# A change to a kernel

A Trainium2 kernel in raw Bass. Each change is traced through the code before it is run; then its result is given, and at the end why.

## The inputs

From the reference program:

~~~python
kernel_name = 'mk_gps_d1_gnn_r8_c9d666'
~~~

The reference program's inputs, by name, type and shape:

~~~text
x: float32 [6250, 256]
src: int32 [106250]
dst: int32 [106250]
edge_attr_194: float32 [106250, 194]
L0_gnn_Wq1: float32 [256, 256]
L0_gnn_bq1: float32 [256]
L0_gnn_Wk1: float32 [256, 256]
L0_gnn_bk1: float32 [256]
L0_gnn_Wv1: float32 [256, 256]
L0_gnn_bv1: float32 [256]
L0_gnn_We1: float32 [194, 256]
L0_gnn_Ws1: float32 [256, 256]
L0_gnn_bs1: float32 [256]
L0_gnn_Wq2: float32 [256, 256]
L0_gnn_bq2: float32 [256]
L0_gnn_Wk2: float32 [256, 256]
L0_gnn_bk2: float32 [256]
L0_gnn_Wv2: float32 [256, 256]
L0_gnn_bv2: float32 [256]
L0_gnn_We2: float32 [194, 256]
L0_gnn_Ws2: float32 [256, 256]
L0_gnn_bs2: float32 [256]
L0_mix_W_qkv: float32 [256, 384]
L0_mix_W_out: float32 [128, 256]
L0_mix_b_out: float32 [256]
L0_ffn_gamma: float32 [256]
L0_ffn_beta: float32 [256]
L0_ffn_Wr: float32 [256, 8]
L0_ffn_br: float32 [8]
L0_ffn_W1: float32 [8, 256, 512]
L0_ffn_b1: float32 [8, 512]
L0_ffn_W2: float32 [8, 512, 256]
L0_ffn_b2: float32 [8, 256]
~~~

## The kernel

This version passes the check below. Parts that the changes do not touch are left out, as marked.

~~~python
from contextlib import ExitStack
import concourse.bass as bass
from concourse import mybir
P = 128
D = 256
H = 4
C = D // H
ED = 194
EK = ED // 2
EP = 112
MH = 128
MC = 32
EX = 8
HID = 512
EPS = 1e-5
FEW = 255.0
# ... lines 17 to 23 stand in the diff
I32 = mybir.dt.int32
U8 = mybir.dt.uint8
U32 = mybir.dt.uint32
ALU = mybir.AluOpType
ACT = mybir.ActivationFunctionType
AX = mybir.AxisListType.X
class Record:
    pass
def sizes(n_nodes, n_edges):
    z = Record()
    z.N, z.E = n_nodes, n_edges
    z.NB = -(-n_nodes // P)
    z.NT = -(-n_edges // P)
    z.NT += -(z.NT + z.NB - 1) % 40
    z.NS = z.NT + z.NB - 1
    z.NSP = -(-z.NS // P) * P
    z.U = z.NSP // P
    z.G = z.NSP // 32
    z.NE = -(-(2 * z.NB + EX - 1) // 6) * 6
    z.UB = max(d for d in range(1, 8) if z.NB % d == 0)
    return z
class Stage:
    def __init__(self, nc, name):
        self.nc, self.name, self.ctx, self.sems = nc, name, ExitStack(), []
    def __enter__(self):
        return self
    def __exit__(self, *a):
        self.ctx.close()
        if self.sems:
            self.nc.clear_and_free_semaphores(self.sems)
            self.nc.all_engine_barrier()
    def sb(self, name, shape, dt=F32):
        return self.ctx.enter_context(self.nc.sbuf_tensor(f"{self.name}_{name}", shape, dt))
    def ps(self, name, shape, dt=F32):
        return self.ctx.enter_context(self.nc.psum_tensor(f"{self.name}_{name}", shape, dt))
    def sem(self, name):
        self.sems.append(self.nc.alloc_semaphore(f"{self.name}_{name}"))
        return self.sems[-1]
    def block(self):
        return self.ctx.enter_context(self.nc.Block())
def table(nc, eng, entries, most):
    return nc.values_load_multi_w_load_instructions(
        entries, engines=[eng.engine], min_val=0, max_val=most,
        skip_runtime_bounds_check_because="plan() makes only tiles, blocks and experts that exist, for any dst in range")[1]
def back(j, ring, unroll):
    return ring if j >= ring else j + unroll - max(k for k in range(unroll) if k % ring == j % ring)
def constants(nc, g):
    with Stage(nc, "const") as st:
        s_iota, s_f = st.sem("s_iota"), st.sem("s_cast")
        pi = st.sb("pi", [P, 1], I32)
        fi = st.sb("fi", [P, P], I32)
        block = st.block()
        @block.gpsimd
        def _(pool):
            nc.gpsimd.iota(pi[:, :], [[0, 1]], base=0, channel_multiplier=1).then_inc(s_iota, 1)
            nc.gpsimd.iota(fi[:, :], [[1, P]], base=0, channel_multiplier=0).then_inc(s_iota, 1)
        @block.vector
        def _(dve):
            dve.wait_ge(s_iota, 2)
            nc.vector.tensor_copy(g.part[:, :], pi[:, :]).then_inc(s_f, 1)
            nc.vector.tensor_copy(g.free[:, :], fi[:, :]).then_inc(s_f, 1)
            dve.wait_ge(s_f, 2)
            nc.vector.tensor_scalar(g.ident[:, :], g.free[:, :], g.part[:, 0:1], None, ALU.is_equal)
            nc.vector.memset(g.ones[:, :], 1.0)
def plan(nc, z, g, src_t, dst_t, dst_first):
    U, NSP, NT = z.U, z.NSP, z.NT
    with Stage(nc, "plan") as st:
        first = st.sb("first", [P, NT], I32)
        fblk = st.sb("fblk", [P, NT], I32)
        iot = st.sb("iot", [P, NT], I32)
        cross = st.sb("cross", [P, NT])
        hit = st.sb("hit", [P, NT])
        sidx = st.sb("sidx", [P, U], I32)
        sval = st.sb("sval", [P, U])
        tS = st.sb("tS", [P, U])
        bS = st.sb("bS", [P, U])
        b128 = st.sb("b128", [P, U])
        tI = st.sb("tI", [P, U], I32)
        bI = st.sb("bI", [P, U], I32)
        srcR = st.sb("srcR", [P, U, P], I32)
# ... lines 104 to 116 left out
        pt = st.ps("pt", [P, 2, 4, P])
# ... lines 118 to 163 left out
        def _(dve):
# ... lines 165 to 209 left out
            link(nc.vector.tensor_scalar(g.oc[:, :], r0[:, 0:z.NS:T], g.part[:, 0:1], C ** -0.5, ALU.is_equal, ALU.mult))
# ... lines 211 to 218 left out
def heads(ap, form):
    return ap.rearrange(form, h=H)
def need(eng, sem, value):
    if not isinstance(value, int) or value > 0:
        eng.wait_ge(sem, value)
# ... lines 224 to 241 left out
def nodes(nc, z, g, layer, a):
    UB, NB, one = z.UB, z.NB, layer == 1
    with Stage(nc, f"nodes{layer}") as st:
# ... lines 245 to 252 left out
        den = st.sb("den", [P, UB, H])
        rden = st.sb("rden", [P, UB, H])
# ... lines 255 to 258 left out
        pj = st.ps("pj", [P, 2, 4 * D])
        pT = st.ps("pT", [P, 2, 2 * D])
        pm = st.ps("pm", [P, 2, 4, P])
# ... lines 262 to 272 left out
        LAG = min(2, UB)
# ... lines 274 to 294 left out
        def _(act):
# ... lines 296 to 310 left out
            def keep_mix(i, j):
                b = i * UB + j
                act.wait_ge(s_pj, b + 1)
                nc.scalar.activation(g.kTm[:, bass.ds(b * P, P)], pm[:, j % 2, 0, :], ACT.Copy)
                nc.scalar.activation(g.vm[:, bass.ds(b * P, P)], pm[:, j % 2, 1, :], ACT.Copy).then_inc(s_evm, 1)
# ... lines 316 to 351 left out
        def _(pe):
# ... lines 353 to 360 left out
            def body(i):
                transpose(i, 0)
                for j in range(UB):
# ... lines 364 to 368 left out
                    if one:
                        need(pe, s_evm, b - back(j, 2, UB) + 1)
                        for n in range(2):
                            for c in range(2):
# ... lines 373 to 375 left out
                                nc.tensor.matmul(pm[:, j % 2, n, :], l, r, start=(c == 0), stop=(c == 1))
# ... lines 377 to 383 left out
        def _(dve):
# ... lines 385 to 408 left out
            def divided(i, j):
                need(dve, s_xn, i * UB + j - UB + 1)
                nc.vector.tensor_tensor(hs[:, j, :].rearrange("p (h c) -> p h c", h=H),
                                        heads(g.acc[:, bass.ds(i * UB + j, 1), :], "p o (h k) -> p (o h) k")[:, :, 0:C],
                                        rden[:, j, :].unsqueeze(2).to_broadcast([P, H, C]), ALU.mult).then_inc(s_h1, 1)
# ... lines 414 to 453 left out
def mix(nc, z, g, a):
    UB, NB, N = z.UB, z.NB, z.N
    with Stage(nc, "mix") as st:
# ... lines 457 to 479 left out
        pe_ = st.ps("pe_", [P, 2, 4, P])
        pc = st.ps("pc", [P, 4, P])
        pg = st.ps("pg", [P, 3, 2 * D])
        po = st.ps("po", [P, 2, 2 * D])
# ... lines 484 to 572 left out
            nc.vector.memset(zero[:, :], 0.0).then_inc(s_z, 1)
            if N < NB * P:
                nc.vector.memset(g.kTm[:, N:NB * P], -FAR)
            nc.vector.tensor_reduce(nmax[:, :], g.kTm[:, 0:N], AX, ALU.max, negate=True).then_inc(s_nm, 1)
            n = [0]
            def link(ins):
                n[0] += 1
                ins.then_inc(s_c, 1)
                dve.wait_ge(s_c, n[0])
            dve.wait_ge(s_io, 2)
            link(nc.vector.tensor_scalar(hrow[:, :], hrow[:, :], 5, None, ALU.arith_shift_right))
            link(nc.vector.tensor_scalar(hcol[:, :], hcol[:, :], 5, None, ALU.arith_shift_right))
            link(nc.vector.tensor_copy(rowf[:, :], hrow[:, 0:1]))
            link(nc.vector.tensor_copy(colf[:, :], hcol[:, :]))
            link(nc.vector.tensor_scalar(mask[:, :], colf[:, :], rowf[:, 0:1], MC ** -0.5, ALU.is_equal, ALU.mult))
            def body(i):
                for j in range(UB):
                    b = i * UB + j
                    dve.wait_ge(s_tr, b + 1)
                    need(dve, s_ctx, b - UB + 1)
                    nc.vector.tensor_copy(ek[:, j, :], pe_[:, j % 2, 0, :]).then_inc(s_ek, 1)
            turns(dve, NB // UB, body)
            dve.wait_ge(s_ctx, NB + 1)
            dve.wait_ge(s_eb, NB)
            link(nc.vector.tensor_reduce(esum[:, :], es[:, :], AX, ALU.add))
            link(nc.vector.reciprocal(rsum[:, :], esum[:, :]))
            nc.vector.scalar_tensor_tensor(out=ctxm[:, :], in0=pc[:, 0, :], scalar=rsum[:, 0:1], in1=mask[:, :],
                                           op0=ALU.mult, op1=ALU.mult).then_inc(s_cm, 1)
            dve.wait_ge(s_ct, 1)
            nc.vector.tensor_copy(ctxT[:, :], pc[:, 1, :]).then_inc(s_ctT, 1)
            dve.wait_ge(s_G, 1)
            nc.vector.tensor_copy(G[:, :], pg[:, 0, 0:D]).then_inc(s_Gs, 1)
            dve.wait_ge(s_M, 2)
            nc.vector.tensor_copy(M[:, :, :], pg[:, 1:3, 0:D]).then_inc(s_Ms, 1)
            dve.wait_ge(s_w, 48)
            def out(i):
                for j in range(UB):
                    b = i * UB + j
                    dve.wait_ge(s_x[j], 32 * i + 32)
                    need(dve, s_st[j], 16 * i)
                    link_x = nc.vector.tensor_tensor(xo[:, j, :], xin[:, j, :], bout[:, :], ALU.add)
                    link_x.then_inc(s_z, 1)
                for j in range(UB):
                    b = i * UB + j
                    dve.wait_ge(s_z, b + 2)
                    dve.wait_ge(s_po, b + 1)
                    nc.vector.tensor_tensor(xo[:, j, :], po[:, j % 2, 0:D], xo[:, j, :], ALU.add).then_inc(s_xo, 1)
            turns(dve, NB // UB, out)
def edges(nc, z, g, layer, a):
    NS, NCH = z.NS, z.NS // T
    with Stage(nc, f"edge{layer}") as st:
        We = st.sb("We", [EP, 2, D])
        ea = st.sb("ea", [EP, HT, 2, P])
        kb = st.sb("kb", [P, 2, HT * P], U8)
        npart = st.sb("npart", [P, 1])
        zero = st.sb("zero", [P, 1])
        oht = st.sb("oht", [P, 2, HT * P])
        ix = st.sb("ix", [P, 2, HT], I32)
        kv = st.sb("kv", [P, HT, 2 * D])
        kj = st.sb("kj", [P, 2, 2, D])
        vj = st.sb("vj", [P, RV, D])
        prod = st.sb("prod", [P, 2, 2, D])
        Lc = st.sb("Lc", [P, 2, H, 32])
        pen = st.sb("pen", [P, 2, 2, P])
        wp = st.sb("wp", [P, 2, 2, T])
        FB = st.sb("FB", [P, 2 * P])
        TT = st.sb("TT", [P, 32])
        X = st.sb("X", [P, 32])
        Y = st.sb("Y", [P, 40])
        R = st.sb("R", [P, 1])
        GX = st.sb("GX", [P, 32])
        GY = st.sb("GY", [P, 32])
        F2 = st.sb("F2", [P, P])
        B2 = st.sb("B2", [P, P])
        Df = st.sb("Df", [P, P])
        dl = st.sb("dl", [P, 1])
        mask4 = st.sb("mask4", [P, H])
        Ym = st.sb("Ym", [P, H])
        fn = st.sb("fn", [P, H])
        ex = st.sb("ex", [P, 2, H, 32])
# ... lines 653 to 661 stand in the diff
        s_pen = [st.sem(f"s_pen{h}") for h in range(2)]
        s_we, s_np, s_far, s_oht, s_ix, s_step, s_spare, s_zero, s_none, s_pe, s_kj, s_vj, s_prod, s_red = (
            st.sem(n) for n in ("s_we", "s_np", "s_far", "s_oht", "s_ix", "s_step", "s_spare", "s_zero", "s_none", "s_pe", "s_kj", "s_vj", "s_prod", "s_red"))
        s_oh, s_w, s_ape, s_acc, s_init = (st.sem(n) for n in ("s_oh", "s_w", "s_ape", "s_acc", "s_init"))
        s_resc, s_vinit, s_off, s_abs = (st.sem(n) for n in ("s_resc", "s_vinit", "s_off", "s_abs"))
        s_mt, s_m, s_D, s_et, s_ex, s_Y = (st.sem(n) for n in ("s_mt", "s_m", "s_D", "s_et", "s_ex", "s_Y"))
        NM = 12
        block = st.block()
        def chunks(eng, chunk, after=2):
            for c in range(PEEL):
                chunk(c, c, c // 2, None, False)
            with eng.Fori(0, (NCH - PEEL) // LOOP) as i:
                kept = None
                for k in range(LOOP):
                    kept = chunk(PEEL + LOOP * i + k, k, PEEL // 2 + LOOP // 2 * i + k // 2, kept, k + 1 < LOOP)
            for c in range(NCH, NCH + after):
                chunk(c, c, c // 2, None, False)
        def main(c):
            return not isinstance(c, int) or c < NCH
        def lagged(c, j):
            return not isinstance(c, int) or 0 <= c * T + j - LAG < NS
        def closed(c):
            return not isinstance(c, int) or 0 < c <= NCH
        @block.sync
        def _(sp):
            sp.dma_start(We[:, :, :], a[f"We{layer}"].rearrange("(c p) n -> p c n", p=EP)).then_inc(s_we, 16)
            def keys(half, h):
                need(sp, s_oht, half - 1)
                sp.sem_inc(s_spare, 1)
                sp.dma_start(kb[:, h, :], g.relD[bass.ds(half * HT, HT), :].rearrange("s e -> (s e)").partition_broadcast(P)).then_inc(s_kb[h], 16)
            keys(0, 0)
            def chunk(c, k0, u, kept, more):
                p = k0 % 2
                for j in range(T):
                    s = c * T + j
                    if j % HT == 0:
                        tiles = table(nc, sp, g.tab[0:1, bass.ds(s, HT)], z.NT - 1)
                    if j == 4:
                        keys(2 * c + 1, 1)
                    if j == 14 and (not isinstance(c, int) or c + 1 < NCH):
                        keys(2 * c + 2, 0)
                    if j == 10:
                        need(sp, s_m, NM * (c - 1) - 1)
                        sp.sem_inc(s_spare, 1)
                        for h in range(H):
                            sp.dma_start(pen[32 * h:32 * h + 32, p, :, :], g.penD[bass.ds(c * T, 32), :, :]).then_inc(s_pen[p], 16)
                        sp.dma_start(wp[:, p, :, :], g.whD[:, bass.ds(c * T, T)].partition_broadcast(P)).then_inc(s_pen[p], 16)
                    need(sp, s_pe, s - HT + 1)
                    sp.dma_start(ea[:, j % HT, :, :].rearrange("p c e -> p (c e)"),
                                 a["ea_t"][bass.ds(tiles[j % HT], 1), :, :].rearrange("o p n -> (o p) n")).then_inc(s_ea[j % HT], 16)
            chunks(sp, chunk, after=0)
        @block.gpsimd
        def _(pool):
            nc.gpsimd.memset(zero[:, :], 0.0).then_inc(s_none, 1)
            nc.gpsimd.memset(g.acc[:, 0:AHEAD, :], 0.0).then_inc(s_zero, 1)
            pool.wait_ge(s_none, 1)
            pool.sem_inc(s_step, 1)
            def chunk(c, k0, u, kept, more):
                p = k0 % 2
                for j in range(T):
                    h = j // HT
                    if j % 4 == 2 and (not isinstance(c, int) or 0 <= c * T + j - 14 < NS):
                        if not main(c):
                            pool.wait_ge(s_vj, NS // 2)
                        pool.wait_ge(s_zero, c * (T // 4) + j // 4 - 2)
                        block = table(nc, pool, g.tab[0:1, bass.ds(z.NSP + c * T + j - 14, 1)], z.NB - 1)[0]
                        nc.gpsimd.tensor_copy(g.acc[:, bass.ds(block + 1, AHEAD - 1), :].rearrange("p b n -> p (b n)"),
                                              zero[:, 0:1].to_broadcast([P, (AHEAD - 1) * A])).then_inc(s_zero, 1)
                    if main(c):
                        if j % HT == 0:
                            need(pool, s_vj, (c - 1) * HT + (h + 1) * (HT // 2))
                            nc.gpsimd.tensor_copy(ix[:, h, :], g.srcS[:, bass.ds(c * T + j, HT)]).then_inc(s_ix, 1)
                            pool.wait_ge(s_ix, 2 * c + h + 1)
                            pool.sem_inc(s_step, 1)
                        if j % 2 == 0:
                            need(pool, s_vj, c * HT + j // 2 - 4)
                            pool.sem_inc(s_step, 1)
                        nc.gpsimd.indirect_dma_start(
                            out=kv[:, j % HT, :], out_offset=None, in_=g.kvD,
                            in_offset=bass.IndirectOffsetOnAxis(ap=ix[:, h, j % HT:j % HT + 1].bitcast(U32), axis=0),
                        ).then_inc(s_kv[j % HT], 16)
            chunks(pool, chunk)
        @block.scalar
        def _(act):
            act.wait_ge(s_np, 1)
            def keyed(half, u, h):
                act.wait_ge(s_kb[h], 16 * u + 16)
                need(act, s_pe, (half - 1) * HT)
                nc.scalar.activation(oht[:, h, :], kb[:, h, :], ACT.Abs, bias=npart[:, 0:1]).then_inc(s_far, 1)
                act.wait_ge(s_far, half + 1)
                nc.scalar.activation(oht[:, h, :], oht[:, h, :], ACT.Relu, bias=g.ones[:, 0:1], scale=-1.0).then_inc(s_oht, 1)
            keyed(0, 0, 0)
            def chunk(c, k0, u, kept, more):
                p = k0 % 2
                for j in range(T):
                    if j == 4 and main(c):
                        keyed(2 * c + 1, c, 1)
                    if j == 14 and (not isinstance(c, int) or c + 1 < NCH):
                        keyed(2 * c + 2, c + 1, 0)
                    if j == 15 and closed(c):
                        act.wait_ge(s_et, c)
                        nc.scalar.activation(ex[:, 1 - p, :, 0:T], ET.rearrange("p (h s) -> p h s", h=H)[:, :, 0:T], ACT.Exp, scale=C ** -0.5)
                        nc.scalar.activation(fn[:, :], FM, ACT.Exp, scale=g.oc[:, bass.ds(c - 1, 1)]).then_inc(s_ex, 1)
                    if lagged(c, j):
                        n = c * T + j - LAG
                        x, slot = (p if j < 16 else 1 - p), (p * T + j + 4) % RV
                        k = (j + 4) % T
                        if j == 16:
                            act.wait_ge(s_ex, c)
                        need(act, s_ape, n - 3)
                        if j % 2 == 0:
                            act.wait_ge(s_vj, c * HT + j // 2 - LAG // 2 + 1)
                        for h in range(H):
                            nc.scalar.activation(w[:, j % 4, h * CA:h * CA + C], vj[:, slot, h * C:(h + 1) * C], ACT.Copy,
                                                 scale=ex[:, x, h, k:k + 1])
                        nc.scalar.activation(w[:, j % 4, :].rearrange("p (h k) -> p h k", h=H)[:, :, C], ex[:, x, :, k], ACT.Copy).then_inc(s_w, 1)
            chunks(act, chunk)
        @block.tensor
        def _(pe):
            pe.wait_ge(s_we, 16)
            pe.wait_ge(s_init, 1)
            def chunk(c, k0, u, kept, more):
                p = k0 % 2
                for j in range(T):
                    s = c * T + j
                    if main(c):
                        pe.wait_ge(s_ea[j % HT], 32 * c + 16 * (j // HT) + 16)
                        need(pe, s_prod, c * HT + j // 2 - 1)
                        for k in range(2):
                            nc.tensor.matmul(ps[:, j % 4, 0:D], ea[:, j % HT, k, :], We[:, k, :], start=(k == 0), stop=(k == 1))
                        block = table(nc, pe, g.tab[0:1, bass.ds(z.NSP + s, 1)], z.NB - 1)[0]
                        if j % HT == 0:
                            pe.wait_ge(s_oht, 2 * c + j // HT + 1)
                        nc.tensor.matmul(ps[:, j % 4, D:2 * D], oht[:, j // HT, (j % HT) * P:(j % HT + 1) * P],
                                         g.q[:, bass.ds(block, 1), 0:D].rearrange("p o d -> p (o d)"), start=True, stop=True).then_inc(s_pe, 1)
                    if closed(c):
                        if j == 5:
                            pe.wait_ge(s_red, c * HT)
                            nc.tensor.transpose(MT, Lc[:, 1 - p, :, :].rearrange("p h s -> p (h s)"), g.ident[:, :]).then_inc(s_mt, 1)
                        if j == 13:
                            pe.wait_ge(s_D, c)
                            pe.wait_ge(s_Y, c)
                            need(pe, s_ex, c - 1)
                            nc.tensor.transpose(ET, Df[:, :], g.ident[:, :])
                            nc.tensor.matmul(FM, g.ones[:, :], Ym[:, :], start=True, stop=True).then_inc(s_et, 1)
                    if lagged(c, j):
                        n = c * T + j - LAG
# ... lines 809 to 817 stand in the diff
            nc.vector.tensor_scalar(npart[:, :], g.part[:, :], -1.0, None, ALU.mult).then_inc(s_np, 1)
            n0 = [0]
            def link(ins):
                n0[0] += 1
                ins.then_inc(s_vinit, 1)
                dve.wait_ge(s_vinit, n0[0])
            link(nc.vector.memset(Lc[:, :, :, :], 0.0))
            link(nc.vector.memset(X[:, :], -FAR))
            link(nc.vector.memset(Y[:, :], -FAR))
            link(nc.vector.memset(R[:, :], -FAR))
            for h in range(H):
                link(nc.vector.tensor_scalar(mask4[:, h:h + 1], g.part[:, :], float(32 * h), None, ALU.is_equal))
            nc.vector.sem_inc(s_init, 1)
            dve.wait_ge(s_zero, 1)
            def onehot(m, par):
# ... lines 833 to 846 stand in the diff
                s = 2 * q
                dve.wait_ge(s_prod, c * HT + q + 1)
                if q == 0:
                    need(dve, s_mt, c - 1)
                nc.vector.tensor_reduce(Lc[:, p, :, s:s + 2].rearrange("p h s -> p s h"),
                                        prod[:, q % 2, :, :].rearrange("p s (h k) -> p s h k", h=H), AX, ALU.add).then_inc(s_red, 1)
            def chunk(c, k0, u, kept, more):
                p = k0 % 2
                o = 1 - p
                rev = slice(None, None, -1)
                past = NM * (c - 1)
                def step(k):
                    dve.wait_ge(s_m, past + k)
                here = kept
                for q in range(HT):
                    j = 2 * q
                    both = slice(j % HT, j % HT + 2)
                    bank = slice(j % 4, j % 4 + 2)
                    e = ps[:, bank, 0:D]
                    if here is None and lagged(c, j):
                        here = blocks(c * T + j - LAG)
                    if q == 3 and closed(c):
                        step(2)
                        nc.vector.transpose(TT[:, :], FB[:, 112:144]).then_inc(s_m, 1)
                    if q == 8 and closed(c):
                        dve.wait_ge(s_ex, c)
                        need(dve, s_acc, (c - 1) * T)
                        at = g.acc[:, bass.ds(here[0], 1), :].rearrange("p o (h k) -> p (o h) k", h=H)
                        nc.vector.tensor_tensor(at, at, fn[:, :].unsqueeze(2).to_broadcast([P, H, CA]), ALU.mult).then_inc(s_resc, 1)
# ... lines 876 to 882 stand in the diff
                        dve.wait_ge(s_pe, c * T + j + 2)
                        nc.vector.tensor_tensor(kj[:, q % 2, :, :], kv[:, both, 0:D], e, ALU.add).then_inc(s_kj, 1)
                    if q == 5 and closed(c):
                        step(11)
                        nc.vector.tensor_tensor(Df[:, :], MT, B2[:, :], ALU.subtract).then_inc(s_D, 1)
                        nc.vector.scalar_tensor_tensor(out=dl[:, :], in0=GX[:, 15:16], scalar=B2[:, 0:1], in1=B2[:, 0:1],
                                                       op0=ALU.min, op1=ALU.subtract).then_inc(s_m, 1)
                    if q == 3 and closed(c):
                        step(4)
                        nc.vector.tensor_tensor_scan(X[:, 1:T + 1], wp[:, o, 0, :], TT[:, 0:T], R[:, 0:1], ALU.add, ALU.max).then_inc(s_m, 1)
                        nc.vector.tensor_tensor_scan(Y[:, T - 1::-1], wp[:, o, 1, rev], TT[:, T - 1::-1], -FAR, ALU.add, ALU.max).then_inc(s_m, 1)
                    if main(c):
                        need(dve, s_w, c * T + j - (RV - 2))
                        nc.vector.tensor_tensor(vj[:, p * T + j:p * T + j + 2, :], kv[:, both, D:2 * D], e, ALU.add).then_inc(s_vj, 1)
                    if q == 5 and closed(c):
                        step(12)
                        nc.vector.tensor_scalar(Ym[:, :], mask4[:, :], dl[:, 0:1], None, ALU.mult).then_inc(s_Y, 1)
                    if q == HT - 1 and not more:
                        then = None
                    elif lagged(c, j + 2):
                        then = blocks(c * T + j + 2 - LAG)
                    else:
                        then = None
                    if q == 3 and closed(c):
                        step(6)
                        nc.vector.tensor_copy(R[:, :], X[:, T:T + 1]).then_inc(s_m, 1)
# ... lines 909 to 915 stand in the diff
                        nc.vector.tensor_tensor(prod[:, q % 2, :, :], kj[:, q % 2, :, :], ps[:, bank, D:2 * D], ALU.mult).then_inc(s_prod, 1)
                    if q == 4 and closed(c):
                        step(8)
                        nc.vector.tensor_tensor_scan(F2[:, :], pen[:, o, 0, :], MT, GX[:, 15:16], ALU.add, ALU.max).then_inc(s_m, 1)
                    if q == 0:
                        if isinstance(c, int) and not 0 < c <= NCH:
                            pass
                        else:
                            reduce(c - 1, o, HT - 1)
                    elif main(c):
                        reduce(c, p, q - 1)
                    if j % HT == 0 and lagged(c, j + 6):
                        onehot(2 * c - (3 if j < HT else 2), 1 if j < HT else 0)
                    if q == 4 and closed(c):
                        step(10)
                        nc.vector.tensor_tensor_scan(B2[:, rev], pen[:, o, 1, rev], F2[:, rev], GY[:, 16:17], ALU.add, ALU.max).then_inc(s_m, 1)
                    if closed(c):
                        if q == 2:
                            dve.wait_ge(s_mt, c)
                            dve.wait_ge(s_pen[o], 80 * (u if p else u - 1) + 80)
                            nc.vector.tensor_tensor_scan(FB[:, 0:P], pen[:, o, 0, :], MT, -FAR, ALU.add, ALU.max).then_inc(s_m, 1)
                            nc.vector.tensor_tensor_scan(FB[:, 2 * P - 1:P - 1:-1], pen[:, o, 1, rev], MTr, -FAR, ALU.add, ALU.max).then_inc(s_m, 1)
                            nc.vector.tensor_copy(X[:, 0:1], R[:, :]).then_inc(s_m, 1)
                return here
            chunks(dve, chunk)
            dve.wait_ge(s_acc, NS)
            dve.sem_inc(s_step, 1)
def finish(nc, z, g, a):
    UB, NB = z.UB, z.NB
    with Stage(nc, "fin") as st:
        Wr = st.sb("Wr", [P, 2, EX])
        br = st.sb("br", [P, EX])
        gam = st.sb("gam", [P, D])
        bet = st.sb("bet", [P, D])
        eps = st.sb("eps", [P, 1])
        sk = st.sb("sk", [P, UB, D])
        den = st.sb("den", [P, UB, H])
        rden = st.sb("rden", [P, UB, H])
        x1 = st.sb("x1", [P, UB, D])
        stat = st.sb("stat", [P, UB, 6])
        mv = st.sb("mv", [P, 2, UB, 2])
        sd = st.sb("sd", [P, 2, UB])
        rs = st.sb("rs", [P, 2, UB])
        xa = st.sb("xa", [P, UB, D])
        xn = st.sb("xn", [P, UB, D])
        xg = st.sb("xg", [P, UB, D])
        xT = st.sb("xT", [P, UB, 2, P])
        pT = st.ps("pT", [P, 2, 2 * D])
        pl = st.ps("pl", [P, 2 * D])
        s_w, s_eps, s_c, s_x1, s_mv, s_sd, s_xn, s_tr, s_xT, s_pl, s_lg, s_r, s_step = (
            st.sem(n) for n in ("s_w", "s_eps", "s_c", "s_x1", "s_mv", "s_sd", "s_xn", "s_tr", "s_xT", "s_pl", "s_lg", "s_r", "s_step"))
        s_sk = [st.sem(f"s_sk{j}") for j in range(UB)]
        s_st = [st.sem(f"s_st{j}") for j in range(UB)]
        s_sn = [st.sem(f"s_sn{j}") for j in range(UB)]
        s_raw, s_gm = st.sem("s_raw"), st.sem("s_gm")
        block = st.block()
        @block.sync
        def _(sp):
            sp.dma_start(Wr[:, :, :], a["Wr"].rearrange("(c p) n -> p c n", p=P)).then_inc(s_w, 16)
            for t, n in ((br, "br"), (gam, "gamma"), (bet, "beta")):
                sp.dma_start(t[:, :], a[n].partition_broadcast(P)).then_inc(s_w, 16)
            def body(i):
                for j in range(UB):
                    b = i * UB + j
                    need(sp, s_x1, b - UB + 1)
                    sp.dma_start(sk[:, j, :], g.skipD[bass.ds(b * P, P), :]).then_inc(s_sk[j], 16)
            turns(sp, NB // UB, body)
        @block.scalar
        def _(act):
            act.wait_ge(s_eps, 1)
            def deviation(i, o):
                act.wait_ge(s_mv, 2 * i + o + 1)
                nc.scalar.activation(sd[:, o, :], mv[:, o, :, 1], ACT.Sqrt, bias=eps[:, 0:1]).then_inc(s_sd, 1)
            def tail(i):
                for j in range(UB):
                    b = i * UB + j
                    act.wait_ge(s_tr, b + 1)
                    need(act, s_pl, b - UB + 1)
                    nc.scalar.activation(xT[:, j, :, :], pT[:, j % 2, 0:D].rearrange("p (c m) -> p c m", c=2), ACT.Copy).then_inc(s_xT, 1)
                    act.dma_start(g.xnD[bass.ds(b * P, P), :], xg[:, j, :]).then_inc(s_sn[j], 16)
# ... lines 996 to 1047 left out
        def _(dve):
# ... lines 1049 to 1055 left out
            def body(i):
# ... lines 1057 to 1062 left out
                at = g.acc[:, bass.ds(i * UB, UB), :]
                link(nc.vector.tensor_scalar(den[:, :, :], heads(at, "p b (h k) -> p b h k")[:, :, :, C], 1e-16, None, ALU.add))
# ... lines 1065 to 1067 left out
                for j in range(UB):
                    need(dve, s_st[j], 16 * i)
                    link(nc.vector.tensor_tensor(x1[:, j, :].rearrange("p (h c) -> p h c", h=H),
                                                 heads(at[:, j, :], "p (h k) -> p h k")[:, :, 0:C],
                                                 rden[:, j, :].unsqueeze(2).to_broadcast([P, H, C]), ALU.mult))
# ... lines 1073 to 1104 left out
def route(nc, z, g, a):
    NB, NE = z.NB, z.NE
    with Stage(nc, "route") as st:
# ... lines 1108 to 1117 left out
        both = st.sb("both", [P, NB, EX])
# ... lines 1119 to 1133 left out
        pr = st.ps("pr", [P, 2, 2 * D])
# ... lines 1135 to 1251 left out
def experts(nc, z, g, a):
    UE, NE, KH = 6, z.NE, HID // P
    with Stage(nc, "exp") as st:
# ... lines 1255 to 1260 left out
        pX = st.ps("pX", [P, 2, 2 * D])
        pH = st.ps("pH", [P, 2, HID])
        pT = st.ps("pT", [P, 2, HID])
        pY = st.ps("pY", [P, 2, 2 * D])
# ... lines 1265 to 1428 left out
def build(nc, z, a, out):
# ... lines 1430 to 1450 left out
    with ExitStack() as whole:
# ... lines 1452 to 1460 left out
        with ExitStack() as graph:
# ... lines 1462 to 1464 left out
            g.oc = keep(graph, "oc", [P, z.NS // T])
            plan(nc, z, g, a["src_t"], a["dst_t"], a["dst_first"])
            g.acc = keep(graph, "acc", [P, z.NB + AHEAD, A])
# ... lines 1468 to 1485 left out
def kernel(**inputs):
# ... lines 1487 to 1505 left out
    lay["Wq_mix_T"] = np.ascontiguousarray(lay["W_qkv"][:, :MH].T)
# ... lines 1507 to 1518 left out
~~~

## The check

Each version is built for the chip and then run in the instruction-level simulator with its race detector on. The run must end, and the outputs must be finite and agree with the reference within bounds. A version can fail by a data race, a semaphore race, a deadlock, NaN or inf, wrong values, a read of memory that it has not written, or a refusal by the build. The simulator fills memory that was never written with NaN and refuses most reads of bytes that still belong to an earlier tile.

## Change 1, to the kernel above

~~~diff
--- before.py
+++ after.py
@@ -17,7 +17,7 @@
 FAR = 1e30
 T, HT, LAG, RV = 20, 10, 36, 40
 AHEAD = 5
-PEEL, LOOP = 4, 10
+PEEL, LOOP = 8, 6
 A = D + H
 CA = C + 1
 F32 = mybir.dt.float32
@@ -653,9 +653,9 @@
         oh = st.sb("oh", [P, 2, HT, P])
         w = st.sb("w", [P, 4, A])
         ps = st.ps("ps", [P, 4, 2 * D])
-        pa = st.ps("pa", [P, 2, 2 * D])
-        pm = st.ps("pm", [P, 2, 2 * D])
-        MT, MTr, ET, FM = pm[:, 0, 0:P], pm[:, 0, P - 1::-1], pm[:, 1, 0:P], pm[:, 0, D:D + H]
+        pa = st.ps("pa", [P, 3, 2 * D])
+        pm = st.ps("pm", [P, 2 * D])
+        MT, MTr, ET, FM = pm[:, 0:P], pm[:, P - 1::-1], pm[:, P:2 * P], pm[:, 2 * P:2 * P + H]
         s_ea = [st.sem(f"s_ea{j}") for j in range(HT)]
         s_kv = [st.sem(f"s_kv{j}") for j in range(HT)]
         s_kb = [st.sem(f"s_kb{h}") for h in range(2)]
@@ -809,9 +809,9 @@
                         if j % HT == 6:
                             pe.wait_ge(s_oh, 2 * c - (2 if j < HT else 1))
                         pe.wait_ge(s_w, n + 1)
-                        need(pe, s_acc, n - 1)
+                        need(pe, s_acc, n - 2)
                         par = 1 if 6 <= j < 16 else 0
-                        nc.tensor.matmul(pa[:, j % 2, 0:A], oh[:, par, (j + 4) % HT, :], w[:, j % 4, :], start=True, stop=True).then_inc(s_ape, 1)
+                        nc.tensor.matmul(pa[:, (k0 * T + j) % 3, 0:A], oh[:, par, (j + 4) % HT, :], w[:, j % 4, :], start=True, stop=True).then_inc(s_ape, 1)
             chunks(pe, chunk)
         @block.vector
         def _(dve):
@@ -833,14 +833,14 @@
                 need(dve, s_ape, HT * m - HT)
                 nc.vector.tensor_tensor(oh[:, par, :, :], g.free[:, :].unsqueeze(1).to_broadcast([P, HT, P]),
                                         g.relS[:, bass.ds(m * HT, HT)].unsqueeze(2).to_broadcast([P, HT, P]), ALU.is_equal).then_inc(s_oh, 1)
-            def add(c, j, b):
+            def add(c, k0, j, b):
                 n = c * T + j - LAG
                 dve.wait_ge(s_ape, n + 1)
                 need(dve, s_acc, n)
                 at = g.acc[:, bass.ds(b, 1), :].rearrange("p o n -> p (o n)")
                 if j % 4 == 1:
                     dve.wait_ge(s_zero, c * (T // 4) + j // 4 - 7)
-                nc.vector.tensor_tensor(at, at, pa[:, j % 2, 0:A], ALU.add).then_inc(s_acc, 1)
+                nc.vector.tensor_tensor(at, at, pa[:, (k0 * T + j) % 3, 0:A], ALU.add).then_inc(s_acc, 1)
             def blocks(n):
                 return table(nc, dve, g.tab[0:1, bass.ds(z.NSP + n, 2)], z.NB - 1)
             def reduce(c, p, q):
@@ -876,7 +876,7 @@
                     if lagged(c, j):
                         if q == 8:
                             dve.wait_ge(s_resc, c)
-                        add(c, j, here[0])
+                        add(c, k0, j, here[0])
                     if main(c):
                         for k in (j % HT, j % HT + 1):
                             dve.wait_ge(s_kv[k], 32 * c + 16 * (j // HT) + 16)
@@ -909,7 +909,7 @@
                         nc.vector.transpose(GX[:, :], X[:, 0:32]).then_inc(s_m, 1)
                         nc.vector.transpose(GY[:, :], Y[:, 1:33]).then_inc(s_m, 1)
                     if lagged(c, j + 1):
-                        add(c, j + 1, here[1])
+                        add(c, k0, j + 1, here[1])
                     here = then
                     if main(c):
                         dve.wait_ge(s_kj, c * HT + q + 1)
~~~

### Trace

1. The hunks in order.
- Hunk 1: PEEL, LOOP go from 4, 10 to 8, 6; touches `chunks` on all five engines, `k0`, `u`, the trip count.
- Hunk 2: `pa` grows from 2 to 3 slots of 512 fp32; `pm` shrinks from [P, 2, 512] to [P, 512]; MT, MTr, ET, FM are re-sliced.
- Hunk 3: the PE wait on `s_acc` goes from n-1 to n-2; the matmul writes `pa` slot `(k0*T+j)%3`.
- Hunk 4: `add` takes `k0` and reads the same slot expression.
- Hunks 5, 6: both calls of `add` pass `k0`.

2. PSUM space. One bank is 512 fp32. `ps` 4 banks, `pa` 3, `pm` 1: 8 banks, 16384 bytes per partition, exactly the limit. Before: 4+2+2 = 8. It fits, and every tensor stays a whole number of banks.

3. Trip count. `sizes` pads so that NS = NT+NB-1 is a multiple of 40, so NCH = NS/20 is even. The passing loop needs (NCH-4) divisible by 10 to cover all chunks; the new one needs (NCH-8) divisible by 6. With both: NCH = 14, 44, 74, ... (14 mod 30). For NCH = 24 or 34, `(NCH-8)//6` drops 4 or 2 chunks, and the tail `range(NCH, NCH+after)` would wait for counts never reached. NCH is not formed here, and this is left open.

4. Parity and `u`. In the loop c = 8+6i+k, so c%2 = k%2 and p is right. u = 4+3i+k//2 = c//2. The wait `s_pen[o] >= 80*(u if p else u-1)+80` at c=8: u=4, p=0, value 320, four loads of parity 1 (chunks 1, 3, 5, 7). Correct.

5. Does the `pa` ring advance by one at each step across the joins? Slot = (20*k0+j)%3.
- Peel, k0=c: first lagged step c=1, j=16 (n=0): 36%3 = 0; n=1: 1; n=2: 2. Last: c=7, j=19: 159%3 = 0.
- Loop entry, k=0, j=0: slot 0 again. Steps n=123 (c=7, j=19) and n=124 (c=8, j=0) both use slot 0.
- Back edge: k=5, j=19: 119%3 = 2, then k=0, j=0: 0. Continuous, as 120%3 = 0.
- Tail, k0=c=NCH with NCH = 8+6m: (160+120m)%3 = 1 after slot 2. For NCH=14: n=243 slot 2, n=244 slot 1, n=242 (j=18 of k=5) 118%3 = 1.
The ring breaks at both joins because PEEL*T = 160 is 1 mod 3.

6. Loop entry, followed through. PE at n=124 runs `pe.wait_ge(s_w, n + 1)` and `need(pe, s_acc, n - 2)`, so `s_acc >= 122`: adds 0..121 are done. It then writes slot 0, which add 123 reads through `pa[:, (k0*T+j)%3, 0:A]`. Does another wait order the write after add 123?
- `s_w >= 125`: ACT at n=124 waits `s_ape >= 121` and `s_vj >= c*HT + j//2 - LAG//2 + 1` = 80-18+1 = 63, raised by DVE in chunk 6. No cover.
- Earlier in PE's step c=8, j=0: `need(pe, s_prod, c*HT + j//2 - 1)` = 79. The 79th `prod` is chunk 7, q=8 (index 78). On DVE, q=8 issues add j=16, add j=17 (n=121), then that `prod`. Adds for j=18, 19 (n=122, 123) belong to q=9 and come after it.
- `s_ea[0] >= 272`: SP needs `s_pe >= s-9`, a PE count. `s_oht >= 17` comes from ACT in chunk 7, j=14, behind `s_pe` and `s_kb`.
- No barrier at the `Fori` entry is printed; each engine opens its own `eng.Fori`.
Nothing orders the PE write of n=124 after DVE's read at n=123: a write-after-read race on `pa` bank 0, with a lost contribution if PE wins.

7. Tail join. PE at n=244 needs `s_acc >= 242`, adds up to 241, and writes slot 1, read by add 242. `main(c)` is false there, so no `s_prod` wait; `s_w` gives `s_vj >= 123`. Unordered as well.

8. Steady ring. Slot of n was last read by add n-3; `s_acc >= n-2` means adds 0..n-3 finished. Correct away from the joins. First uses n=0,1,2 need values <= 0, which `need` skips, on fresh slots.

9. `pm` bytes. MT columns 0:128, ET 128:256, FM 256:260; disjoint and inside 512. MTr `pm[:, P-1::-1]` runs 127 down to 0, the reverse of MT. FM's `start=True` clears bits of the bank, not data, and nothing accumulates there. Values are unaffected by the slicing.

10. `pm` bank. ET now shares the bank with MT and FM. The Trainium skill, "PSUM — Partial Sum Buffer", states that two engines on one bank and quadrant at once collide, even on disjoint columns and even read against read. The pairs on ET:
- PE writes ET (c, j=13) after `s_D >= c`. `Df` is DVE's last MT read of that chunk (q=5), issued after `step(11)`, which covers the earlier scans that read MT. Ordered.
- ACT reads ET (c, j=15) after `s_et >= c`. Ordered against the ET and FM writes.
- PE's next MT write (c+1, j=5) waits `s_red >= (c+1)*HT`. That last reduce is in DVE chunk c+1, q=0, after DVE's `dve.wait_ge(s_ex, c)` at chunk c, q=8. `s_ex` is raised by the `fn` activation, issued after the ET read; FM already relied on this chain in bank 0. The ET read carries no increment of its own and is covered through the following ACT instruction; it was equally covered so for `need(pe, s_ex, c - 1)` before the next ET write, and the Trainium skill does not say more than that the ACT queue is strict FIFO.
- DVE's MT reads in chunk c+1 follow `s_mt >= c+1`, hence the same chain.
No new conflict is shown here; a small doubt stays on the unmarked ET read.

11. Calls of `add`. `add(c, k0, j+1, ...)` computes (k0*T+j+1)%3, equal to PE's slot for that step, so writer and reader agree on the bank everywhere; only reuse distance is broken. The `acc` waits `s_acc >= n`, `s_zero` and `s_resc` are unchanged.

12. Weighing. The missing order at n=123/124 exists on every schedule, whenever the loop runs once, and is reached at chunk 8 of the first `edges` stage, before any tail deadlock from step 3 could arise. The tail join of step 7 comes later. Build refusal is not indicated: PSUM fits exactly. The forecast is a data race on `pa` slot 0 between PE's matmul and DVE's add at loop entry.

Verdict before the run: it fails with a data race (chance of passing: 5 in 100).

### Result

The version failed with a data race.

~~~text
PsumBankConflict: PSUM bank conflict (core 0): DVE READ(edge1_pa) and the earlier PE WRITE(edge1_pa) both use PSUM bank 4, partitions 0-31, and nothing orders them: the earlier instruction is PE instruction #1335 and engine DVE is only synchronized with PE instructions through #1331.
Prior Instruction I-13431 :  PE Matmult wait:S[edge1_s_acc]>=R[PE_tmp_13428] out=[dt.float32@edge1_pa_set:[[1536, 128], [1, 260]]] in=[dt.float32@edge1_w_set:[[1040, 128], [1, 260]], dt.float32@edge1_oh_set+512:[[2560, 128], [1, 128]]] start_tensor_calc=True stop_tensor_calc=True tile_size=(128, 128) tile_position=(0, 0)  update:S[edge1_s_ape]++1
Current Instruction I-19552 : DVE TensorTensor out=[dt.float32@acc_set:R[DVE_tmp_19557][[14040, 128], [1, 260]]] in=[dt.float32@acc_set:R[DVE_tmp_19557][[14040, 128], [1, 260]], dt.float32@edge1_pa_set:[[1536, 128], [1, 260]]] op=AluOpType.add  update:S[edge1_s_acc]++1
~~~

## Trying a fix

Steps 5 to 7 found this: PE #1335, four PE instructions after #1331, fits matmul n=124 rewriting the `edge1_pa` slot (PSUM bank 4) that add 123 reads. The repair must continue the ring at both joins; passing `PEEL + k` as `k0` also preserves parity, since PEEL is even.

~~~diff
--- before.py
+++ after.py
@@ -674,5 +674,5 @@
                 kept = None
                 for k in range(LOOP):
-                    kept = chunk(PEEL + LOOP * i + k, k, PEEL // 2 + LOOP // 2 * i + k // 2, kept, k + 1 < LOOP)
+                    kept = chunk(PEEL + LOOP * i + k, PEEL + k, PEEL // 2 + LOOP // 2 * i + k // 2, kept, k + 1 < LOOP)
             for c in range(NCH, NCH + after):
                 chunk(c, c, c // 2, None, False)
~~~

Slots now run 159%3 = 0 to 160%3 = 1 at entry, 279%3 = 0 to 1 at the back edge, and 0 to 1 at the tail, so `s_acc >= n - 2` covers every reuse. No count or space changes. The risks are an NCH for which (NCH-8) is not divisible by 6, which would deadlock in the tail, and the shared `pm` bank, whose printed waits appear sufficient. A pass is likely. Chance of passing: 82 in 100.

The patched version passed the check.

The pass confirms that continuing `k0` across the joins orders `pa` reuse; the patched version was not run on a chip. It cures the fault and gives up no part of the change or its overlap. "The repair must continue the ring at both joins" is too strong: a stricter `s_acc` wait there would also order the reuse. The feared trip-count deadlock did not occur for these inputs. No run tested the re-sliced `pm` alone.

## Why change 1 failed

The rule comes from the code: `need(pe, s_acc, n - 2)` lets step `n` reuse only a slot whose last use was step `n - 3` or earlier, so under this wait any three consecutive steps must use three different slots. Before the change, `j % 2` with even T kept the two-slot ring continuous for `n - 1`.

A chip can be harmed (not run): if the matmul of step 124 runs before add 123, it overwrites product 123. The page that step 10 names also states that overlapping accesses by two engines to one bank and quadrant raise an error and corrupt reads.

The trace in hindsight. Steps 5 and 6 decided it, and their numbers recount.

Step 10 is false in "does not say more than that the ACT queue is strict FIFO": the Trainium skill, "ScalarE: Activation LUTs", also states that back-to-back ACTIVATEs overlap by about 93 ns.

Step 7's numbers rest on an assumed NCH=14; the tail slot is 1 for any NCH = 8+6m, and that race was not run separately. The patched version keeps PEEL, LOOP = 8, 6 and the one-bank `pm`. Its pass settles step 3's trip-count doubt for these inputs, and step 10's doubt in the simulator only.

To carry over. When a ring's depth, the peel count or the unroll count changes and the slot comes from a static unroll index, compute the slot on both sides of every join (peel to loop, back edge, loop to tail). Confirm that the reuse distance is nowhere shorter than the semaphore wait that frees the slot allows.
